# A change to a kernel

A Trainium2 kernel in raw Bass. Each change is traced through the code before it is run; then its result is given, and at the end why.

## The inputs

From the reference program:

~~~python
kernel_name = 'mk_conv_seq_d2_conv_nhwc128_r2_6e53fd'
~~~

The reference program's inputs, by name, type and shape:

~~~text
x: float32 [1, 256, 256, 64]
L0_conv_mask: float32 [1, 256, 256]
L0_conv_ln_w: float32 [64]
L0_conv_ln_b: float32 [64]
L0_conv_W_ap: float32 [64, 64]
L0_conv_b_ap: float32 [64]
L0_conv_W_ag: float32 [64, 64]
L0_conv_b_ag: float32 [64]
L0_conv_W_bp: float32 [64, 64]
L0_conv_b_bp: float32 [64]
L0_conv_W_bg: float32 [64, 64]
L0_conv_b_bg: float32 [64]
L0_conv_W_z: float32 [64, 64]
L0_conv_b_z: float32 [64]
L1_conv_ln1_w: float32 [64]
L1_conv_ln1_b: float32 [64]
L1_conv_left1: float32 [64, 64]
L1_conv_left2: float32 [64, 64]
L1_conv_right1: float32 [64, 64]
L1_conv_right2: float32 [64, 64]
L1_conv_ln2_w: float32 [64]
L1_conv_ln2_b: float32 [64]
L1_conv_out_w: float32 [64, 64]
L1_conv_gate: float32 [64, 64]
~~~

## The kernel

This version passes the check below. Parts that the changes do not touch are left out, as marked.

~~~python
from contextlib import ExitStack
import concourse.bass as bass
from concourse import mybir
F32 = mybir.dt.float32
BF16 = mybir.dt.bfloat16
ALU = mybir.AluOpType
ACT = mybir.ActivationFunctionType
P = 128
C = 64
N = 256
HALVES = N // P
EPS = 1e-5
ROOT_C = C ** 0.5
GUESS = float(0x5f375a86 - (1 << 30) - (1 << 22))
ROOT_FACTOR = 1.5 * ROOT_C
I32 = mybir.dt.int32
COLS = 8
STEPS = P // COLS
GRP = 16
GROUPS = P // GRP
CHUNKS = HALVES * GROUPS
CG = 8
GROUPS_C = C // CG
RING = 4
START = 4
def after(n):
    return START + 1 + n
QUADRANTS = [("z", 0, 0), ("z", 1, 0), ("z", 0, 1), ("z", 1, 1),
             ("x", 0, 0), ("x", 1, 0), ("x", 1, 1), ("x", 0, 1),
             ("p", 1, 1), ("p", 1, 0), ("p", 0, 0), ("p", 0, 1)]
X_BASE, P_BASE, LAST_BASE, M_END = 4 * STEPS, 8 * STEPS, 11 * STEPS, 12 * STEPS
def step(m):
    kind, rh, ch = QUADRANTS[m // STEPS]
    return kind, rh, ch, COLS * (m % STEPS)
def chunk_of(k):
    gens = [(0, "rhs", "col", 0), (0, "lhs", "row", 0), (0, "lhs", "row", 1), (0, "rhs", "col", 1)]
    if k < 4 * CHUNKS:
        layer, op, kind, half = gens[k // CHUNKS]
        i = k % CHUNKS
    elif k < 6 * CHUNKS:
        layer, op, kind, half = 1, ("lhs", "rhs")[k % 2], "row", 1
        i = (k - 4 * CHUNKS) // 2
    else:
        layer, op, kind, half = 1, ("rhs", "lhs")[k // CHUNKS - 6], "row", 0
        i = k % CHUNKS
    return layer, op, kind, half, i % GROUPS, i // GROUPS
DIRECT = CHUNKS
K_END = 8 * CHUNKS
LOAD_OF = {}
# ... lines 50 to 56 left out
FIRST_OF = {}
LAST_OF = {_k: _k for _k in range(DIRECT)}
# ... lines 59 to 61 left out
NEEDS = [2 * CHUNKS, 3 * CHUNKS, 4 * CHUNKS, 4 * CHUNKS, 6 * CHUNKS, 7 * CHUNKS, 8 * CHUNKS, 8 * CHUNKS]
RESTORED = {3: "lhs", 7: "rhs"}
UNITS = 2 * GROUPS_C
Z_LAGS = dict(load=-2, stats=0, centre=1, norm=2, high=2, low=3, turn_x=3, xt=4,
              col=4, store=5, project=4, gates=5, make=6)
X_LAGS = dict(turn=0, turn_out=0, mix=1, load=1, add=2, keep=3, stats=3, centre=5,
              norm=5, high=5, low=6, turn_x=7, xt=7, store=8, project=0, gates=0, make=1)
P_LAGS = dict(stats=-2, centre=0, norm=1, turn=1, turn_out=2, mix=2, spread=-1,
              gate=1, gate_out=3, scale=3, load=3, residual=4, store=5, gate_load=-3, project=0, gates=1, make=1)
LATE_Z_LAGS = dict(Z_LAGS, turn_x=4, xt=5, col=5, store=6)
LAGS = {
    "z": Z_LAGS,
    "last z": LATE_Z_LAGS,
    "z in contraction": LATE_Z_LAGS,
    "second half": dict(LATE_Z_LAGS, project=0, gates=0, make=1, load=-4),
    "x with chunks": X_LAGS,
    "x in contraction": X_LAGS,
# ... lines 79 to 84 left out
def schedule():
    ticks = []
    def tick(phase, m=None, halves=(), unit=None, spill=None):
        ticks.append((phase, m, tuple(halves), unit, spill))
    def contraction(q, steps={}, spills={}):
        for u in range(UNITS):
            tick("z in contraction", steps.get(u), unit=(q, u), spill=spills.get(u))
    for m in range(3 * STEPS):
        tick("z", m, [m])
    for m in range(3 * STEPS, Z_LATE - 2):
        tick("last z", m)
    for i in range(8):
        tick("second half", {3: Z_LATE - 2, 4: Z_LATE - 1}.get(i), [48 + 2 * i, 49 + 2 * i], spill=(0, 0, 0) if i == 6 else None)
    contraction(0, dict(zip((0, 1, 3, 4, 6, 7, 9, 10), range(Z_LATE, 4 * STEPS))),
                {2: (0, 0, 1), 4: (0, 1, 0), 6: (0, 0, 2), 8: (0, 1, 1), 10: (0, 0, 3), 12: (0, 1, 2), 15: (0, 1, 3)})
    for n in range(STEPS):
        tick("x with chunks", X_BASE + n, [64 + 2 * n, 65 + 2 * n])
    contraction(1)
    for n in range(STEPS):
        tick("x with chunks", X_BASE + STEPS + n, [96 + 2 * n, 97 + 2 * n])
    contraction(2)
    for n in range(STEPS):
        tick("x in contraction", X_BASE + 2 * STEPS + n, unit=(3, n))
    for n in range(2 * STEPS):
        tick("x every other tick", X_BASE + 3 * STEPS + n // 2 if n % 2 == 0 else None,
             [128 + 2 * n, 129 + 2 * n], spill=(1, 0, (n - 20) // 3) if n in (20, 23, 26, 29) else None)
    contraction(4, {}, {2 * n: (1, 1, n) for n in range(4)})
    for n in range(STEPS):
        tick("p with chunks", P_BASE + n, [192 + 2 * n, 193 + 2 * n])
    contraction(5)
    for n in range(STEPS):
        tick("p with chunks", P_BASE + STEPS + n, [224 + 2 * n, 225 + 2 * n])
    contraction(6)
    for n in range(STEPS):
        tick("p in contraction", P_BASE + 2 * STEPS + n, unit=(7, n))
    for _ in range(3):
        tick("end")
    for n in range(STEPS):
        tick("p alone", P_BASE + 3 * STEPS + n)
    for _ in range(8):
        tick("end")
    return ticks
Z_LATE = 56
OTHERS_AT = 7
TICKS = schedule()
T_END = len(TICKS)
def due_stages():
    steps, halves, of_half = {}, {}, {}
    for t, (phase, m, hs, _, _) in enumerate(TICKS):
        for stage, lag in LAGS.get(phase, {}).items():
            if stage in ("project", "gates", "make"):
                for h in hs:
                    halves.setdefault((stage, t + lag), []).append(h)
                    of_half[(stage, h)] = t + lag
            elif m is not None:
                steps.setdefault((stage, t + lag), []).append(m)
                of_half[(stage, "step", m)] = t + lag
    return steps, halves, of_half
DUE_STEPS, DUE_HALVES, TICK_OF = due_stages()
def due(stage, t, kinds="zxp"):
    return [m for m in DUE_STEPS.get((stage, t), []) if step(m)[0] in kinds]
def due_halves(stage, t):
    return DUE_HALVES.get((stage, t), [])
def unit_at(t):
    return TICKS[t][3] if 0 <= t < T_END else None
MASK_FIRST, FIRST_MASKS = 22, 3 * C // 4
def first_masks_at(t):
    return range(max(0, t - MASK_FIRST), min(FIRST_MASKS, t - MASK_FIRST + 1))
VECTOR_MASKS = {0: ("lhs", 1, 2), 1: ("lhs", 0, 2), 2: ("rhs", 0, 2)}
EARLY = range(DIRECT + GROUPS, DIRECT + GROUPS + 6)
def ring_before(n):
    return n - 8 if n in (DIRECT + 14, DIRECT + 15) else n - 2
def ring_uses(n):
    return (n - DIRECT) // 2 + 1 - (3 if n >= DIRECT + 14 else 0)
def load_tick(n):
    layer, _, kind, half, group, other = chunk_of(FIRST_OF[n])
    last = 2 * STEPS + STEPS - 1 if n in EARLY else 0
    if kind == "row":
        last = STEPS * (QUADRANTS.index(("z" if layer == 0 else "x", half, other)) + 1) - 1
    else:
        last = X_BASE - 1
    stored = TICK_OF[("store", "step", last)]
    if n in EARLY:
        return stored + (n - EARLY[0]) // 2
    free = TICK_OF[("project", 2 * LAST_OF[ring_before(n)] + 1)]
    return max(stored, free)
LOADS_AT = {}
for _n in sorted(FIRST_OF):
    LOADS_AT.setdefault(load_tick(_n), []).append(_n)
def count_groups():
    groups, before = 0, {}
    for _, _, halves, unit, _ in TICKS:
        for h in halves:
            before[h] = groups
        if unit and unit[1] % 2:
            groups += 1
    return before
GROUPS_BEFORE = count_groups()
def first_after_contraction(h):
    return GROUPS_BEFORE[h] != GROUPS_BEFORE.get(h - 2, 0)
def centre_on_pool(m):
    return m < P_BASE
def triangle_layers(nc, x, mask, ln_w, ln_b, W_ap, b_ap, W_ag, b_ag, W_bp, b_bp, W_bg, b_bg,
# ... lines 188 to 190 left out
    xt_dram = [nc.dram_tensor(f"xt{n}", [HALVES, P, GROUPS, N, GRP], BF16).ap() for n in range(2)]
    xcol_dram = nc.dram_tensor("xcol", [HALVES, P, P, P], BF16).ap()
    x1_dram = nc.dram_tensor("x1", [N, N, C], F32).ap()
    spill_dram = [nc.dram_tensor(f"spill{n}", [P, HALVES, C, P], F32).ap() for n in range(2)]
    with ExitStack() as ctx:
        def sb(name, shape, dt=F32):
            return ctx.enter_context(nc.sbuf_tensor(name, shape, dt))
        def sem(name):
            return ctx.enter_context(nc.semaphore(name))
        operand = {"lhs": sb("lhs", [P, HALVES, C, P]), "rhs": sb("rhs", [P, HALVES, C, P])}
        quad = sb("quad", [P, P, C])
        lhs_0 = operand["lhs"][:, 0].rearrange("p c j -> p (c j)")
        quad_0 = quad[:, :, :].rearrange("p j c -> p (j c)")
        def quadrant(q):
            if q == 3:
                return lhs_0.rearrange("p (c b n) -> p c b n", c=C, b=2)
            if q == 7:
                return quad_0.rearrange("p (g j c) -> p j g c", g=GROUPS_C, c=CG)
            return (quad_0 if q < 4 else lhs_0).rearrange("p (j c) -> p j c", c=C)
        def operand_of(layer, op, kh):
            if layer == 1 and op == "lhs" and kh == 0:
                return quad_0.rearrange("p (c j) -> p c j", j=P)
            return operand[op][:, kh]
        chunk = sb("chunk", [P, 2, P * GRP], BF16)
        sig = sb("sig", [P, 2, C, COLS])
        masks = sb("masks", [P, 2, HALVES, N])
        mask_kj, mask_ki = masks[:, 0], masks[:, 1]
        xin = sb("xin", [P, RING, COLS, C])
        xc = sb("xc", [P, 2, COLS, C])
        split = sb("split", [P, 2, COLS, 2, C], BF16)
        gt = split[:, :, :, :, :].bitcast(F32).rearrange("p b t a c -> p b t (a c)")
        xt = sb("xt", [P, 2, GROUPS, GRP, GRP], BF16)
        gchunk = xt[:, 0].rearrange("p g j r -> p (g j r)")
        gspread = [xt[:, 1].rearrange("p g j r -> p (g j r)"),
# ... lines 225 to 239 left out
        banks = [ctx.enter_context(nc.psum_tensor(f"bank{n}", [P, 2, 512], F32)) for n in range(2)]
        ps_t = ctx.enter_context(nc.psum_tensor("ps_t", [P, COLS // 2, P], F32))
        ps_w = ctx.enter_context(nc.psum_tensor("ps_w", [P, COLS, C], F32))
        ps_x = ctx.enter_context(nc.psum_tensor("ps_x", [P, 2, COLS, P], BF16))
# ... lines 244 to 252 left out
        chunk_landed = [sem(f"chunk_landed{n}") for n in range(2)]
        early_landed = [sem(f"early_landed{n}") for n in range(len(EARLY))]
        gchunk_landed = [sem(f"gchunk_landed{n}") for n in range(2)]
        gate_spread = sem("gate_spread")
# ... lines 257 to 264 left out
        x_turned, xt_done = sem("x_turned"), sem("xt_done")
        projected, gated, made = sem("projected"), sem("gated"), sem("made")
        masked_p, masked_v = sem("masked_p"), sem("masked_v")
        contracted, quad_done = sem("contracted"), sem("quad_done")
        turned, turned_out = sem("turned"), sem("turned_out")
# ... lines 270 to 272 left out
        def centred_by(m):
            return (centred_p, after(m)) if m < P_BASE else (centred_v, after(m - P_BASE))
        def normed_by(m):
            return (normed_v, after(m)) if m < X_BASE else (normed_p, after(m - X_BASE))
        def roots_of(pair):
            if OTHERS_AT + 5 <= 2 * pair < X_BASE:
                return ps_w[:, pair % 2, 0:2 * COLS].rearrange("p (s t) -> p s t", s=2)
            return rstd[:, pair % 2]
        def root_of(m):
            return roots_of(m // 2)[:, m % 2]
        scratch = quad[:, :, :].rearrange("p j c -> p (j c)")
        at = [0]
        def temp(rows, width):
            at[0] += width
            assert at[0] <= 6144
            return scratch[0:rows, at[0] - width:at[0]]
        staged = [scratch[:, 6144 + 512 * n:6144 + 512 * (n + 1)].bitcast(BF16) for n in range(4)]
        sig_staged = [sig[:, n].rearrange("p c t -> p (c t)").bitcast(BF16) for n in range(2)]
        SIG_STAGED = Z_LATE
        def col_buffer(m):
            if m < 2 * STEPS:
                return chunk[:, (m // 2) % 2, P * COLS * (m % 2):P * COLS * (m % 2 + 1)]
            if m < SIG_STAGED:
                return staged[m % 4]
            return sig_staged[m % 2]
        early = [scratch[:, 1024 * n:1024 * (n + 1)].bitcast(BF16) for n in range(len(EARLY))]
        sets = [
            (w_lhs[0], W_ag, W_ap, b_ag, b_ap, 0), (w_rhs[0], W_bg, W_bp, b_bg, b_bp, 0),
# ... lines 301 to 315 left out
        PAIRED = X_BASE + 2 * STEPS + 1
        opair_2 = masks[:, 0].rearrange("p h n -> p (h n)").rearrange("p (n k) -> p n k", k=P)
        def opair_of(m):
            return opair_2 if PAIRED <= m < P_BASE and m % 2 else opair[:, :, :]
        def pairs_of_buffers(m):
            return 2 if PAIRED <= m < P_BASE else 1
        def gchunk_of(w):
            return gchunk if w < CHUNKS else chunk[:, w % 2]
        def column(v):
            return v.rearrange("(c a) -> c a", a=1)
        def row(v):
            return v.rearrange("(a c) -> a c", a=1)
        def set_loads(n):
            dst, wg, wv, bg, bv, layer = sets[n]
            todo = [(raw[n][:, 0:C], wg)]
            if wv is not None:
                todo.append((raw[n][:, C:2 * C], wv))
            if bg is not None:
                todo += [(bias_row[n][:, 0:C], row(bg)), (bias_row[n][:, C:2 * C], row(bv))]
            return todo
        def norm_loads(n):
            w, b = ((ln_w, ln_b), (ln1_w, ln1_b))[n]
            return [(norm_w[n], column(w)), (norm_b[n], column(b))]
        FIRST_SET, OTHER_SETS = 1, (0, 2, 3, 4)
        first_loads = set_loads(FIRST_SET) + norm_loads(0)
        loads = [(mask_kj[:, :, :], mask[0].rearrange("(h p) j -> p h j", p=P))]
        loads += set_loads(0) + norm_loads(1)
        act_loads = set_loads(2) + set_loads(3) + set_loads(4)
        for n, v in enumerate((ln2_w, ln2_b)):
            act_loads += [(ln2[h * C:(h + 1) * C, n:n + 1], column(v)) for h in range(2)]
        act_loads.append((bz, row(b_z).broadcast_to([P, C])))
        loads_diag = [(w_out[n][h * C:(h + 1) * C, h * C:(h + 1) * C], w)
                      for n, w in enumerate((W_z, out_w)) for h in range(2)]
        loads_diag += [(w_pairs[h:P:2, h * C:(h + 1) * C], W_z) for h in range(2)]
        FIRST_LOADED = 16 * len(first_loads)
        LOADED = 16 * (len(loads) + len(act_loads) + len(loads_diag))
        def by_group(columns):
            return columns.rearrange("p (g j r) -> p j g r", g=GROUPS, r=GRP)
        def by_vector(columns):
            return columns.rearrange("p (j g r) -> p j g r", g=GROUPS, r=GRP)
        block = ctx.enter_context(nc.Block())
        @block.sync
        def _(sp):
            for s in x_stored:
                sp.sem_inc(s, 16)
            def load_x(m):
                kind, rh, ch, c0 = step(m)
                sp.wait_ge(*centred_by(m - RING))
                if m - RING >= X_BASE:
                    sp.wait_ge(x_stored[m % RING], 16 * ((m - RING - X_BASE) // RING + 2))
                if m == P_BASE:
                    for n in range(RING):
                        sp.wait_ge(x_stored[n], 16 * (4 * STEPS // RING + 1))
                src = x1_dram if kind == "p" else x3
                sp.dma_start(xin[:, m % RING], src[rh * P:(rh + 1) * P, ch * P + c0:ch * P + c0 + COLS, :]
                             ).then_inc(x_landed[m % RING], 16)
            def load_chunk(n):
                layer, _, kind, half, group, other = chunk_of(FIRST_OF[n])
                if n in EARLY:
                    sp.wait_ge(ready, 2)
# ... lines 376 to 379 left out
                if kind == "row":
                    quadrant = QUADRANTS.index(("z" if layer == 0 else "x", half, other))
                    for b in range(2):
                        sp.wait_ge(xt_stored[b], 16 * 4 * (quadrant + 1))
                    sp.dma_start(dst.rearrange("p (g j r) -> p g j r", g=1, r=GRP),
                                 xt_dram[layer][half, :, group:group + 1, other * P:(other + 1) * P, :]
                                 ).then_inc(landed, 16)
                else:
# ... lines 388 to 392 left out
            def load_gate(m):
                _, rh, ch, c0 = step(m)
                w = (m - P_BASE) // 2
                if w == 0:
                    for b in range(2):
                        sp.wait_ge(xt_stored[b], 16 * 32)
                if w == CHUNKS:
                    sp.wait_ge(projected, after(2 * K_END - 1))
                sp.wait_ge(gate_spread, after(w - 1 if w < CHUNKS else w - 2))
                sp.dma_start(gchunk_of(w).rearrange("p (g j r) -> p g j r", g=GROUPS, r=GRP),
                             xt_dram[1][rh, :, :, ch * P + c0:ch * P + c0 + GRP, :]
                             ).then_inc(gchunk_landed[w % 2], 16)
            def store_x(m):
                _, rh, ch, c0 = step(m)
                sp.wait_ge(added, after(m - X_BASE))
                sp.dma_start(x1_dram[rh * P:(rh + 1) * P, ch * P + c0:ch * P + c0 + COLS, :],
                             xin[:, m % RING]).then_inc(x_stored[m % RING], 16)
            def store_xt(m):
                kind, rh, ch, c0 = step(m)
                pair = m // 2
                sp.wait_ge(xt_done, after(m))
                sp.dma_start(xt_dram[kind == "x"][rh, :, :, ch * P + c0 - COLS:ch * P + c0 + COLS, :],
                             xt[:, pair % 2]).then_inc(xt_stored[pair % 2], 16)
            def store_cols(m):
                _, rh, _, c0 = step(m)
                sp.wait_ge(col_done, after(m))
                sp.dma_start(xcol_dram[rh, :, c0:c0 + COLS, :],
                             col_buffer(m).rearrange("p (j r) -> p j r", r=P)
                             ).then_inc(col_stored[m % 4], 16)
            def store_out(m):
                _, rh, ch, c0 = step(m)
                sp.wait_ge(summed, after(m - P_BASE))
                sp.dma_start(out3[rh * P:(rh + 1) * P, ch * P + c0:ch * P + c0 + COLS, :],
                             xin[:, m % RING]).then_inc(x_stored[m % RING], 16)
            def spill(layer, kh, part):
                if layer == 0:
                    if kh == 0:
                        sp.wait_ge(masked_p, 2 * C // 4 + C // 16 * (part + 1))
                    else:
                        sp.wait_ge(masked_v, UNITS // 4 * (part + 1))
                else:
                    sp.wait_ge(made, after(2 * (NEEDS[4] - (0 if kh else CHUNKS)) - 1))
                cs = slice(C // 4 * part, C // 4 * (part + 1))
                sp.dma_start(spill_dram[layer][:, kh, cs, :],
                             operand["lhs" if layer == 0 else "rhs"][:, kh, cs, :]
                             ).then_inc(spilled[layer][kh], 16)
            def restore(layer, group):
                q = 2 if layer == 0 else 6
                if group == 0:
                    for kh in range(HALVES):
                        sp.wait_ge(spilled[layer][kh], 16 * 4)
                sp.wait_ge(contracted, after(GROUPS_C * q + group))
                cs = slice(CG * group, CG * (group + 1))
                sp.dma_start(operand["lhs" if layer == 0 else "rhs"][:, :, cs, :],
                             spill_dram[layer][:, :, cs, :]).then_inc(restored[group], 16)
            for m in range(RING):
# ... lines 449 to 456 left out
            for t in range(T_END):
# ... lines 458 to 471 left out
                for m in due("gate_load", t):
                    if m % 2 == 0:
                        load_gate(m)
                if TICKS[t][4]:
                    spill(*TICKS[t][4])
                unit = unit_at(t)
                if unit and unit[0] in (2, 6) and unit[1] % 2:
                    restore(0 if unit[0] == 2 else 1, unit[1] // 2)
            for n in range(RING):
                sp.wait_ge(x_stored[n], 16 * (1 + 8 * STEPS // RING))
        @block.gpsimd
        def _(pool):
            g = nc.gpsimd
            for s in (centred_p, summed, normed_p):
                pool.sem_inc(s, START)
            g.memset(ident[:, :], 0.0).then_inc(idents, 1)
            for w in (*w_out, w_pairs):
                last = g.memset(w[:, :], 0.0)
            last.then_inc(zeroed, 1)
            g.memset(ones_b[:, :], 1.0).then_inc(idents, 1)
            pool.wait_ge(idents, 2)
            g.affine_select(out=ident[:, :], in_=ident[:, :], compare_op=ALU.not_equal, fill=1.0,
                            base=0, pattern=[[-1, P]], channel_multiplier=1).then_inc(idents, 1)
            def mask_operand(n):
                kh, c = n // (C // 4) % 2, 4 * (n % (C // 4))
                op, table = ("rhs", mask_kj) if n < 2 * C // 4 else ("lhs", mask_ki)
                if n == 0:
                    pool.wait_ge(ready, 2)
                if c == 0:
                    pool.wait_ge(made, after(CHUNKS * (n // (C // 4) + 1) - 1))
                part = operand[op][:, kh, c:c + 4, :]
                g.tensor_tensor(part, part, table[:, kh, 0:P].unsqueeze(1).broadcast_to([P, 4, P]),
                                ALU.mult).then_inc(masked_p, 1)
            def centre(m):
                h = m % 2
                pool.wait_ge(stats_done, after(m))
                pool.wait_ge(low_done, after(m - 2))
                g.tensor_tensor(xc[:, h, :, 1:], xin[:, m % RING, :, 1:],
                                stats[:, m % 4, :, 1:2].broadcast_to([P, COLS, C - 1]),
                                ALU.subtract).then_inc(centred_p, 1)
            def normalise(m):
                h, lo = m % 2, 0 if m >= P_BASE else 1
                pool.wait_ge(*centred_by(m))
                pool.wait_ge(rooted, after(m // 2))
                g.tensor_tensor(xc[:, h, :, lo:], xc[:, h, :, lo:],
                                root_of(m).unsqueeze(2).broadcast_to([P, COLS, C - lo]),
                                ALU.mult).then_inc(normed_p, 1)
            def add_residual(m):
                pool.wait_ge(scaled, after(m - P_BASE))
                pool.wait_ge(x_landed[m % RING], 16 * (m // RING + 1))
                g.tensor_tensor(xin[:, m % RING], xin[:, m % RING], gt[:, m % 2], ALU.add
                                ).then_inc(summed, 1)
            for t in range(T_END):
                for n in first_masks_at(t):
                    mask_operand(n)
                for m in due("centre", t, "zx"):
                    centre(m)
                for m in due("residual", t):
                    add_residual(m)
                for m in due("norm", t, "xp"):
                    normalise(m)
        @block.scalar
        def _(act):
            a = nc.scalar
            for s in (high_done, xt_done, col_done, gated, quad_done, turned_out, gate_sig,
                      gate_spread):
                act.sem_inc(s, START)
            for dst, src in act_loads:
                act.dma_start(dst, src).then_inc(loaded, 16)
            act.wait_ge(idents, 3)
            def gates(h):
                s = h % 2
                act.wait_ge(projected, after(h))
                act.wait_ge(made, after(h - 2))
                if h in (64, 65):
                    act.wait_ge(col_stored[s], 16 * STEPS // 2)
                    act.wait_ge(col_stored[s + 2], 16 * STEPS // 2)
                v = banks[s][:, :, :].rearrange("p b (t c) -> p c (b t)", c=2 * C)
                a.activation(sig[:, s], v[:, 0:C, :], ACT.Sigmoid).then_inc(gated, 1)
            def high(m):
                h = m % 2
                act.wait_ge(*normed_by(m))
                act.wait_ge(x_turned, after(m - 2))
                a.activation(split[:, h, :, 0, 1:], xc[:, h, :, 1:], ACT.Copy
                             ).then_inc(high_done, 1)
            def turn_out(m):
                o = m - X_BASE
                act.wait_ge(turned, after(o))
                act.wait_ge(mixed, after(o - pairs_of_buffers(m)))
                if m == PAIRED:
                    act.wait_ge(masked_v, 3 * UNITS)
                if m < P_BASE:
                    a.activation(opair_of(m), ps_t[:, :, :], ACT.Copy).then_inc(turned_out, 1)
                else:
                    a.activation(opair_of(m), ps_t[:, :, :], ACT.Identity, scale=ln2[:, 0:1],
                                 bias=ln2[:, 1:2]).then_inc(turned_out, 1)
            def xt_out(m):
                h, pair = m % 2, m // 2
                act.wait_ge(x_turned, after(m))
                if pair >= 2:
                    act.wait_ge(xt_stored[pair % 2], 16 * (pair // 2))
                a.activation(xt[:, pair % 2, :, COLS * h:COLS * (h + 1), :].rearrange("p g j r -> p j g r"),
                             ps_x[:, h].rearrange("p j (g r) -> p j g r", r=GRP), ACT.Copy
                             ).then_inc(xt_done, 1)
            def col_out(m):
                act.wait_ge(x_turned, after(m))
                if m < 2 * STEPS:
                    act.wait_ge(projected, after(m - 4))
                elif m < SIG_STAGED:
                    if m == 2 * STEPS:
                        act.wait_ge(ready, 2)
                    if m - 4 >= 2 * STEPS:
                        act.wait_ge(col_stored[m % 4], 16 * ((m - 4 - 2 * STEPS) // 4 + 1))
                else:
                    act.wait_ge(made, after(2 * NEEDS[0] - 1))
                    if m - 2 >= SIG_STAGED:
                        act.wait_ge(col_stored[(m - 2) % 4], 16 * ((m - 2 - 2 * STEPS) // 4 + 1))
                a.activation(col_buffer(m).rearrange("p (j r) -> p j r", r=P), ps_x[:, m % 2], ACT.Copy
                             ).then_inc(col_done, 1)
            def gate_out(m):
                n, h = m - P_BASE, m % 2
                act.wait_ge(gate_mm, after(n))
                act.wait_ge(summed, after(n - 2))
                if n < 2:
                    act.wait_ge(x_turned, after(P_BASE - 1))
                a.activation(gt[:, h], ps_g[h], ACT.Sigmoid).then_inc(gate_sig, 1)
            def spread_gate(m):
                w = (m - P_BASE) // 2
                act.wait_ge(gchunk_landed[w % 2], 16 * (w // 2 + 1))
                act.wait_ge(gate_mm, after(2 * w - 3))
                if w == 1:
                    act.wait_ge(mixed, after(4 * STEPS - 1))
                a.activation(by_vector(gspread[w % 2]), by_group(gchunk_of(w)), ACT.Copy).then_inc(gate_spread, 1)
            def fill_quadrant(e):
                q, n = e // GROUPS_C, e % GROUPS_C
                if e == 0:
                    for b in range(4):
                        act.wait_ge(col_stored[b], 16 * (SIG_STAGED - 2 * STEPS) // 4)
                if q == 4 and n == 0:
                    act.wait_ge(turned, after(4 * STEPS - 1))
                if q in (5, 6) and n == 0:
                    act.wait_ge(*centred_by(P_BASE + (q - 4) * STEPS - 1))
                act.wait_ge(contracted, after(e))
                src = banks[n % 2][:, :, :].rearrange("p b (c j) -> p (b c) j", j=P)
                if q == 3:
                    dst = quadrant(3)[:, n * CG:(n + 1) * CG]
                    src = src.rearrange("p c (n b) -> p c b n", b=2)
                else:
                    dst = quadrant(7)[:, :, n] if q == 7 else quadrant(q)[:, :, n * CG:(n + 1) * CG]
                    src = src.rearrange("p c j -> p j c")
                a.activation(dst, src, ACT.Copy).then_inc(quad_done, 1)
            for t in range(T_END):
                for m in due("xt", t):
                    xt_out(m)
                for m in due("gate_out", t):
                    gate_out(m)
                unit = unit_at(t - 1)
                if unit and unit[1] % 2:
                    fill_quadrant(GROUPS_C * unit[0] + unit[1] // 2)
                for m in due("col", t):
                    col_out(m)
# ... lines 633 to 642 left out
        def _(dve):
            v = nc.vector
            for s in (stats_done, rooted, centred_v, normed_v, low_done, made, added, scaled):
                dve.sem_inc(s, START)
            chain = [0]
            def link(ins):
                chain[0] += 1
                ins.then_inc(prep_v, 1)
                dve.wait_ge(prep_v, chain[0])
# ... lines 652 to 656 left out
            def prepare_first():
                v.memset(fold, 0.0)
                link(v.memset(put_bias[0], 0.0))
                for h in range(2):
                    last = v.tensor_scalar(fold[:, h * C + 1:(h + 1) * C], ident[0:C, 1:C], ROOT_FACTOR, None,
                                           ALU.mult)
                link(last)
                for h in range(2):
                    v.memset(fold[0:1, h * C + 1:(h + 1) * C], -ROOT_FACTOR)
                dve.wait_ge(first_loaded, FIRST_LOADED)
                v.tensor_copy(put_bias[0][:, 0:1], norm_b[0])
                link(v.tensor_scalar(scaled_w[FIRST_SET], raw[FIRST_SET], norm_w[0], None, ALU.mult))
            def keep_first():
                w = sets[FIRST_SET][0]
                dve.wait_ge(prep_pe, 1)
                link(v.tensor_copy(w[:, 0, :], prep_ps[FIRST_SET]))
                v.tensor_tensor(w[:, 1, :], prep_ps[FIRST_SET], w[:, 0, :], ALU.subtract).then_inc(ready, 1)
            def prepare_others():
                v.memset(put_bias[1], 0.0)
                link(v.memset(bz_rows[:, :], 0.0))
                dve.wait_ge(loaded, LOADED)
                v.tensor_copy(put_bias[1][:, 0:1], norm_b[1])
                for n in OTHER_SETS:
                    last = v.tensor_scalar(scaled_w[n], raw[n], norm_w[sets[n][5]], None, ALU.mult)
                link(last)
            def prepare_bias():
                link(v.tensor_copy(bz_part[0], bz))
                link(v.tensor_tensor(bz_rest[0], bz, bz_part[0], ALU.subtract))
                link(v.tensor_copy(bz_part[1], bz_rest[0]))
                link(v.tensor_tensor(bz_rest[1], bz_rest[0], bz_part[1], ALU.subtract))
                link(v.tensor_copy(bz_part[2], bz_rest[1]))
                for n in range(3):
                    v.tensor_copy(bz_rows[32 * n:32 * n + 1, :], bz_part[n][32 * n:32 * n + 1, :])
            def keep_others():
                dve.wait_ge(prep_pe, 2)
                for n in OTHER_SETS:
                    w = C if sets[n][2] is None else 2 * C
                    v.tensor_copy(sets[n][0][:, 0, :], prep_ps[n][:, 0:w])
                v.tensor_copy(mask_ki[:, 0, :], ps_t[:, 0:2, :].rearrange("p a b -> p (a b)"))
                v.tensor_copy(mask_ki[:, 1, :], ps_t[:, 2:4, :].rearrange("p a b -> p (a b)"))
                link(v.tensor_scalar(ln2[:, 0:1], ln2[:, 0:1], ROOT_FACTOR, None, ALU.mult))
                for n in OTHER_SETS:
                    w = C if sets[n][2] is None else 2 * C
                    last = v.tensor_tensor(sets[n][0][:, 1, :], prep_ps[n][:, 0:w], sets[n][0][:, 0, :],
                                           ALU.subtract)
                last.then_inc(ready, 1)
            def make(h):
                layer, op, kind, half, group, other = chunk_of(h // 2)
                s = h % 2
                if first_after_contraction(h):
                    dve.wait_ge(contracted, after(GROUPS_BEFORE[h] - 1))
                if h // 2 == 2 * CHUNKS:
                    dve.wait_ge(spilled[0][0], 16 * 4)
                if h // 2 == 2 * CHUNKS + GROUPS:
                    dve.wait_ge(spilled[0][1], 16 * 4)
                if h // 2 == 6 * CHUNKS:
                    dve.wait_ge(spilled[1][0], 16 * 4)
                if h // 2 == 6 * CHUNKS + GROUPS:
                    dve.wait_ge(spilled[1][1], 16 * 4)
                dve.wait_ge(gated, after(h))
                if h // 2 == 4 * CHUNKS:
                    dve.wait_ge(turned, after(3 * STEPS - 1))
                dst = operand_of(layer, op, other)[:, :, GRP * group + COLS * s:GRP * group + COLS * (s + 1)]
                ps = banks[s][:, :, :].rearrange("p b (t c) -> p c (b t)", c=2 * C)
                v.tensor_tensor(dst, ps[:, C:2 * C, :], sig[:, s], ALU.mult).then_inc(made, 1)
            def mask_unit(q, u):
                op, low_kh, high_kh = VECTOR_MASKS[q]
                table, half = (mask_ki, P * (q == 1)) if op == "lhs" else (mask_kj, P)
                dve.wait_ge(made, after(2 * NEEDS[q] - 1))
                part = operand[op][:, low_kh:high_kh, CG // 2 * u:CG // 2 * (u + 1), :]
                v.tensor_tensor(part, part, table[:, low_kh:high_kh, half:half + P].unsqueeze(2).broadcast_to(
                    [P, high_kh - low_kh, CG // 2, P]), ALU.mult).then_inc(masked_v, 1)
            def statistics(m):
                kind, _, _, c0 = step(m)
                dve.wait_ge(*centred_by(m - 4))
                dve.wait_ge(rooted, after(m // 2 - 2))
                if kind == "z":
                    dve.wait_ge(x_landed[m % RING], 16 * (m // RING + 1))
                if kind == "x":
                    dve.wait_ge(added, after(m - X_BASE))
                if kind == "p":
                    dve.wait_ge(quad_done, after(GROUPS_C * (5 + (m - P_BASE) // STEPS) - 1))
                for c in range(0, COLS, 2):
                    if m >= LAST_BASE:
                        src = quadrant(7)[:, c0 + c:c0 + c + 2].rearrange("p a g c -> p g c a")
                    elif kind == "p":
                        src = quadrant(4)[:, c0 + c:c0 + c + 2].rearrange("p a c -> p c a")
                    else:
                        src = xin[:, m % RING, c:c + 2, :].rearrange("p a c -> p c a")
                    last = v.bn_stats(stats[:, m % 4, c:c + 2, :].rearrange("p a s -> p (a s)"), src)
                    if c == COLS - 2:
                        last.then_inc(stats_done, 1)
                    root_in_gap()
            unfinished = []
            def root(pair, n):
                before = 8 * pair
                if n == 0:
                    dve.wait_ge(rooted, after(pair - 1))
                    dve.wait_ge(stats_done, after(2 * pair + 1))
                    v.tensor_scalar(minus_var[:, :, :], stats[:, 2 * (pair % 2):2 * (pair % 2) + 2, :, 2],
                                    C * EPS, -0.5, ALU.add, ALU.mult).then_inc(newton, 1)
                if n == 1:
                    dve.wait_ge(newton, before + 1)
                    v.tensor_scalar(guess[:, :, :].bitcast(I32), minus_var[:, :, :].bitcast(I32),
                                    -0.5, GUESS, ALU.mult, ALU.add).then_inc(newton, 1)
                if n in (2, 6):
                    dve.wait_ge(newton, before + n)
                    v.tensor_tensor(term[:, :, :], guess[:, :, :], guess[:, :, :], ALU.mult).then_inc(newton, 1)
                if n == 3:
                    dve.wait_ge(newton, before + 3)
                    v.tensor_tensor(term[:, :, :], term[:, :, :], minus_var[:, :, :], ALU.mult).then_inc(newton, 1)
                if n == 4:
                    dve.wait_ge(newton, before + 4)
                    v.scalar_tensor_tensor(term[:, :, :], term[:, :, :], 5 / 3, term[:, :, :], ALU.add, ALU.mult
                                           ).then_inc(newton, 1)
                if n == 5:
                    dve.wait_ge(newton, before + 5)
                    v.scalar_tensor_tensor(guess[:, :, :], term[:, :, :], 1.25, guess[:, :, :], ALU.add, ALU.mult
                                           ).then_inc(newton, 1)
                if n == 7:
                    dve.wait_ge(newton, before + 7)
                    v.scalar_tensor_tensor(term[:, :, :], term[:, :, :], 2.25, minus_var[:, :, :], ALU.mult, ALU.mult
                                           ).then_inc(newton, 1)
                if n == 8:
                    dve.wait_ge(newton, before + 8)
                    dve.wait_ge(*normed_by(2 * pair - 3))
                    v.scalar_tensor_tensor(roots_of(pair), term[:, :, :], 1.5, guess[:, :, :], ALU.add, ALU.mult
                                           ).then_inc(rooted, 1)
            def root_in_gap():
                if unfinished:
                    pair, n = unfinished.pop()
                    root(pair, n)
                    if n < 8:
                        unfinished.append((pair, n + 1))
            def add(m):
                dve.wait_ge(mixed, after(m - X_BASE))
                dve.wait_ge(x_landed[m % RING], 16 * (m // RING + 1))
                v.tensor_tensor(xin[:, m % RING], xin[:, m % RING], ps_w[:, :, :], ALU.add
                                ).then_inc(added, 1)
            def normalise(m):
                h = m % 2
                dve.wait_ge(*centred_by(m))
                dve.wait_ge(rooted, after(m // 2))
                v.tensor_tensor(xc[:, h, :, 1:], xc[:, h, :, 1:],
                                root_of(m).unsqueeze(2).broadcast_to([P, COLS, C - 1]),
                                ALU.mult).then_inc(normed_v, 1)
            def centre(m):
                h, c0 = m % 2, step(m)[3]
                if m - 2 >= P_BASE:
                    dve.wait_ge(turned, after(m - X_BASE - 2))
                else:
                    dve.wait_ge(low_done, after(m - 2))
                dve.wait_ge(stats_done, after(m))
                mean = stats[:, m % 4, :, 1:2]
                if m >= LAST_BASE:
                    v.tensor_tensor(xc[:, h].rearrange("p t (g c) -> p t g c", c=CG), quadrant(7)[:, c0:c0 + COLS],
                                    mean.unsqueeze(3).broadcast_to([P, COLS, GROUPS_C, CG]),
                                    ALU.subtract).then_inc(centred_v, 1)
                else:
                    v.tensor_tensor(xc[:, h], quadrant(4)[:, c0:c0 + COLS], mean.broadcast_to([P, COLS, C]),
                                    ALU.subtract).then_inc(centred_v, 1)
            def low(m):
                h = m % 2
                dve.wait_ge(high_done, after(m))
                v.tensor_tensor(split[:, h, :, 1, 1:], xc[:, h, :, 1:], split[:, h, :, 0, 1:],
                                ALU.subtract).then_inc(low_done, 1)
            def scale(m):
                n, h = m - P_BASE, m % 2
                dve.wait_ge(gate_sig, after(n))
                dve.wait_ge(mixed, after(m - X_BASE))
                v.tensor_tensor(gt[:, h], ps_w[:, :, :], gt[:, h], ALU.mult).then_inc(scaled, 1)
            for t in range(T_END):
                halves = due_halves("make", t)
                begun_earlier = list(unfinished)
                root_in_gap()
                for h in halves[:-1]:
                    make(h)
                    root_in_gap()
                for m in due("stats", t):
                    statistics(m)
                    while unfinished:
                        root_in_gap()
                    if m % 2:
                        unfinished.append((m // 2, 0))
                        root_in_gap()
                for h in halves[-1:]:
                    make(h)
                    root_in_gap()
                unit = unit_at(t)
                if unit and unit[0] in VECTOR_MASKS:
                    mask_unit(*unit)
                    root_in_gap()
                for m in due("scale", t):
                    scale(m)
                    root_in_gap()
                for m in due("low", t, "z"):
                    low(m)
                    root_in_gap()
                for m in due("norm", t, "z"):
                    while unfinished and unfinished[0][0] == m // 2:
                        root_in_gap()
                    normalise(m)
                    root_in_gap()
                for m in due("centre", t, "p"):
                    centre(m)
                    root_in_gap()
                for m in due("add", t):
                    add(m)
                    root_in_gap()
                while begun_earlier and unfinished and unfinished[0][0] == begun_earlier[0][0]:
                    root_in_gap()
                for m in due("low", t, "x"):
                    low(m)
                    root_in_gap()
                if t == 1:
                    prepare_first()
# ... lines 873 to 881 left out
        def _(pe):
# ... lines 883 to 886 left out
            def prepare(n):
                w = C if sets[n][2] is None else 2 * C
                dst = prep_ps[n][:, 0:w]
                mm(dst, fold, scaled_w[n], start=True, stop=False)
                last = mm(dst, put_bias[sets[n][5]], raw[n], start=False, stop=sets[n][3] is None)
                if sets[n][3] is not None:
                    last = mm(dst, ident[0:1, :], bias_row[n], start=False, stop=True)
                return last
            def prepare_first():
                pe.wait_ge(prep_v, 3)
                pe.wait_ge(first_loaded, FIRST_LOADED)
                prepare(FIRST_SET).then_inc(prep_pe, 1)
            def prepare_others():
                pe.wait_ge(prep_v, 6)
                pe.wait_ge(loaded, LOADED)
                for n in OTHER_SETS:
                    prepare(n)
                for kh in range(HALVES):
                    for ih in range(HALVES):
                        last = nc.tensor.transpose(ps_t[:, 2 * kh + ih, :],
                                                   mask_kj[:, ih, kh * P:(kh + 1) * P], ident[:, :])
                last.then_inc(prep_pe, 1)
            def project(h):
                k, s = h // 2, h % 2
                layer, op, kind, half, group, other = chunk_of(k)
                if h == 0:
                    pe.wait_ge(ready, 1)
# ... lines 914 to 918 left out
                else:
# ... lines 920 to 923 left out
                    else:
                        pe.wait_ge(chunk_landed[n % 2], 16 * ring_uses(n))
                        buf = chunk[:, n % 2]
                pe.wait_ge(made, after(h - 2))
                if first_after_contraction(h):
                    pe.wait_ge(quad_done, after(GROUPS_BEFORE[h] - 2 + s))
                w = (w_lhs if op == "lhs" else w_rhs)[layer]
                ps = banks[s][:, :, :].rearrange("p b (t c) -> p (b t) c", c=2 * C)
                for n in range(COLS):
                    vec = COLS * s + n
                    if kind == "row":
                        x_vec = buf.rearrange("p (j r) -> p j r", r=GRP)[:, :, vec]
                    else:
                        x_vec = buf.rearrange("p (j r) -> p j r", r=P)[:, vec, :]
                    mm(ps[:, n, :], x_vec, w[:, 0, :], start=True, stop=False)
                    last = mm(ps[:, n, :], x_vec, w[:, 1, :], start=False, stop=True)
                last.then_inc(projected, 1)
            def contract(q, u):
                e, part = GROUPS_C * q + u // 2, u % 2
                if u == 0:
                    pe.wait_ge(made, after(2 * NEEDS[q] - 1))
                if q == 0:
                    pe.wait_ge(masked_p, FIRST_MASKS - UNITS + u + 1)
                if q in VECTOR_MASKS:
                    pe.wait_ge(masked_v, UNITS * q + u + 1)
                if part == 0:
                    if q in RESTORED:
                        pe.wait_ge(restored[u // 2], 16 * (1 + q // 4))
                    pe.wait_ge(quad_done, after(e - 2))
                bank = banks[(u // 2) % 2][:, :, :].rearrange("p b (c j) -> p (b c) j", j=P)
                for n in range(CG // 2 * part, CG // 2 * (part + 1)):
                    c = u // 2 * CG + n
                    for kh in range(HALVES):
                        last = mm(bank[:, n], operand_of(q // 4, "lhs", kh)[:, c, :], operand["rhs"][:, kh, c, :],
                                  start=kh == 0, stop=kh == HALVES - 1)
                if part == 1:
                    last.then_inc(contracted, 1)
            def turn(m):
                o, c0 = m - X_BASE, step(m)[3]
                pe.wait_ge(turned_out, after(o - 1))
                if m < P_BASE:
                    pe.wait_ge(quad_done, after(GROUPS_C * (o // STEPS + 1) - 1))
                    if o < 3 * STEPS:
                        src = quadrant(0)[:, c0:c0 + COLS].rearrange("p (a b) c -> p a (b c)", b=2)
                    else:
                        src = quadrant(3)[:, :, :, c0 // 2:c0 // 2 + COLS // 2].rearrange("p c b n -> p n (c b)")
# ... lines 970 to 975 left out
            def mix(m):
# ... lines 977 to 979 left out
                if m < P_BASE:
# ... lines 981 to 983 left out
                    mm(ps_w[:, :, :], ones_b[:, :],
                       bz_rows[:, :].unsqueeze(1).broadcast_to([P, COLS, C]), start=True, stop=True)
                else:
                    layer, w = 1, w_out[1]
# ... lines 988 to 993 left out
            def turn_x(m):
                h = m % 2
                pe.wait_ge(low_done, after(m))
                pe.wait_ge(xt_done, after(m - 2))
                pe.wait_ge(col_done, after(min(m - 2, X_BASE - 1)))
                for n in range(COLS):
                    last = nc.tensor.transpose(ps_x[:, h, n, :],
                                               split[:, h, n].rearrange("p a c -> p (a c)"),
                                               ident_b[:, :])
                last.then_inc(x_turned, 1)
            def gate_product(m):
                n, h = m - P_BASE, m % 2
                if n < 2:
                    pe.wait_ge(xt_done, after(P_BASE - 1))
                pe.wait_ge(gate_spread, after(n // 2))
                pe.wait_ge(gate_sig, after(n - 2))
                for c in range(COLS):
                    x_vec = gspread[(n // 2) % 2].rearrange("p (j r) -> p j r", r=P)[:, COLS * h + c, :]
                    mm(ps_g[h][:, c, :], x_vec, w_gate[:, 0, :], start=True, stop=False)
                    last = mm(ps_g[h][:, c, :], x_vec, w_gate[:, 1, :], start=False, stop=True)
                last.then_inc(gate_mm, 1)
            for t in range(T_END):
                for m in due("turn_x", t):
                    turn_x(m)
                for m in due("gate", t):
                    gate_product(m)
                if unit_at(t):
                    contract(*unit_at(t))
                for h in due_halves("project", t):
                    project(h)
# ... lines 1024 to 1033 left out
_INS = ['x', 'L0_conv_mask', 'L0_conv_ln_w', 'L0_conv_ln_b', 'L0_conv_W_ap', 'L0_conv_b_ap',
# ... lines 1035 to 1038 left out
_OUTS = [((1, 256, 256, 64), 'float32')]
def kernel(**inputs):
# ... lines 1041 to 1046 left out
    for name in _INS:
        a = _np.ascontiguousarray(inputs[name])
        arrays[f"in_{name}_dram"] = a
        args.append(nc.dram_tensor(f"in_{name}_dram", a.shape, _mybir.dt.from_np(a.dtype), kind="ExternalInput").ap())
    for i, (shape, dtype) in enumerate(_OUTS):
        dt = _mybir.dt.from_np(_np.dtype(dtype))
        args.append(nc.dram_tensor(f"out_{i}_dram", shape, dt, kind="ExternalOutput").ap())
    triangle_layers(nc, *args)
    r = _run(nc, [arrays], core_ids=[0])
    got = tuple(r.results[0][f"out_{i}_dram"] for i in range(len(_OUTS)))
    return got[0]
~~~

## The check

Each version is built for the chip and then run in the instruction-level simulator with its race detector on. The run must end, and the outputs must be finite and agree with the reference within bounds. A version can fail by a data race, a semaphore race, a deadlock, NaN or inf, wrong values, a read of memory that it has not written, or a refusal by the build. The simulator fills memory that was never written with NaN and refuses most reads of bytes that still belong to an earlier tile.

## Change 1, to the kernel above

~~~diff
--- before.py
+++ after.py
@@ -128,6 +128,8 @@
 OTHERS_AT = 7
 TICKS = schedule()
 T_END = len(TICKS)
+LATER_MASKS = {unit[0]: t - 7 for t, (_, _, _, unit, _) in enumerate(TICKS)
+               if unit and unit[0] in (1, 2) and unit[1] == 0}
 def due_stages():
     steps, halves, of_half = {}, {}, {}
     for t, (phase, m, hs, _, _) in enumerate(TICKS):
@@ -147,10 +149,12 @@
     return DUE_HALVES.get((stage, t), [])
 def unit_at(t):
     return TICKS[t][3] if 0 <= t < T_END else None
+def later_masks_at(t):
+    return [(q, t - LATER_MASKS[q]) for q in (1, 2) if 0 <= t - LATER_MASKS[q] < UNITS]
 MASK_FIRST, FIRST_MASKS = 22, 3 * C // 4
 def first_masks_at(t):
     return range(max(0, t - MASK_FIRST), min(FIRST_MASKS, t - MASK_FIRST + 1))
-VECTOR_MASKS = {0: ("lhs", 1, 2), 1: ("lhs", 0, 2), 2: ("rhs", 0, 2)}
+VECTOR_MASKS = {0: "lhs", 1: "lhs", 2: "rhs"}
 EARLY = range(DIRECT + GROUPS, DIRECT + GROUPS + 6)
 def ring_before(n):
     return n - 8 if n in (DIRECT + 14, DIRECT + 15) else n - 2
@@ -502,6 +506,14 @@
                 part = operand[op][:, kh, c:c + 4, :]
                 g.tensor_tensor(part, part, table[:, kh, 0:P].unsqueeze(1).broadcast_to([P, 4, P]),
                                 ALU.mult).then_inc(masked_p, 1)
+            def mask_later(q, u):
+                op = VECTOR_MASKS[q]
+                table, half = (mask_ki, P * (q == 1)) if op == "lhs" else (mask_kj, P)
+                if u == 0:
+                    pool.wait_ge(made, after(2 * (NEEDS[q] - GROUPS) - 1))
+                part = operand[op][:, 0, CG // 2 * u:CG // 2 * (u + 1), :]
+                g.tensor_tensor(part, part, table[:, 0, half:half + P].unsqueeze(1).broadcast_to(
+                    [P, CG // 2, P]), ALU.mult).then_inc(masked_p, 1)
             def centre(m):
                 h = m % 2
                 pool.wait_ge(stats_done, after(m))
@@ -530,6 +542,8 @@
                     add_residual(m)
                 for m in due("norm", t, "xp"):
                     normalise(m)
+                for q, u in later_masks_at(t):
+                    mask_later(q, u)
         @block.scalar
         def _(act):
             a = nc.scalar
@@ -560,6 +574,7 @@
                 act.wait_ge(mixed, after(o - pairs_of_buffers(m)))
                 if m == PAIRED:
                     act.wait_ge(masked_v, 3 * UNITS)
+                    act.wait_ge(masked_p, FIRST_MASKS + 2 * UNITS)
                 if m < P_BASE:
                     a.activation(opair_of(m), ps_t[:, :, :], ACT.Copy).then_inc(turned_out, 1)
                 else:
@@ -720,12 +735,12 @@
                 ps = banks[s][:, :, :].rearrange("p b (t c) -> p c (b t)", c=2 * C)
                 v.tensor_tensor(dst, ps[:, C:2 * C, :], sig[:, s], ALU.mult).then_inc(made, 1)
             def mask_unit(q, u):
-                op, low_kh, high_kh = VECTOR_MASKS[q]
+                op = VECTOR_MASKS[q]
                 table, half = (mask_ki, P * (q == 1)) if op == "lhs" else (mask_kj, P)
                 dve.wait_ge(made, after(2 * NEEDS[q] - 1))
-                part = operand[op][:, low_kh:high_kh, CG // 2 * u:CG // 2 * (u + 1), :]
-                v.tensor_tensor(part, part, table[:, low_kh:high_kh, half:half + P].unsqueeze(2).broadcast_to(
-                    [P, high_kh - low_kh, CG // 2, P]), ALU.mult).then_inc(masked_v, 1)
+                part = operand[op][:, 1, CG // 2 * u:CG // 2 * (u + 1), :]
+                v.tensor_tensor(part, part, table[:, 1, half:half + P].unsqueeze(1).broadcast_to(
+                    [P, CG // 2, P]), ALU.mult).then_inc(masked_v, 1)
             def statistics(m):
                 kind, _, _, c0 = step(m)
                 dve.wait_ge(*centred_by(m - 4))
@@ -829,8 +844,13 @@
                 halves = due_halves("make", t)
                 begun_earlier = list(unfinished)
                 root_in_gap()
-                for h in halves[:-1]:
+                unit = unit_at(t)
+                ahead = halves if unit else halves[:-1]
+                for h in ahead:
                     make(h)
+                    root_in_gap()
+                if unit and unit[0] in VECTOR_MASKS:
+                    mask_unit(*unit)
                     root_in_gap()
                 for m in due("stats", t):
                     statistics(m)
@@ -839,12 +859,8 @@
                     if m % 2:
                         unfinished.append((m // 2, 0))
                         root_in_gap()
-                for h in halves[-1:]:
+                for h in halves[len(ahead):]:
                     make(h)
-                    root_in_gap()
-                unit = unit_at(t)
-                if unit and unit[0] in VECTOR_MASKS:
-                    mask_unit(*unit)
                     root_in_gap()
                 for m in due("scale", t):
                     scale(m)
@@ -942,9 +958,8 @@
                 e, part = GROUPS_C * q + u // 2, u % 2
                 if u == 0:
                     pe.wait_ge(made, after(2 * NEEDS[q] - 1))
-                if q == 0:
-                    pe.wait_ge(masked_p, FIRST_MASKS - UNITS + u + 1)
                 if q in VECTOR_MASKS:
+                    pe.wait_ge(masked_p, FIRST_MASKS - UNITS + UNITS * q + u + 1)
                     pe.wait_ge(masked_v, UNITS * q + u + 1)
                 if part == 0:
                     if q in RESTORED:
~~~

### Trace

1. Hunks in diff order.
   - `LATER_MASKS`: start ticks for q=1 and q=2, seven ticks before unit 0.
   - `later_masks_at`, and `VECTOR_MASKS` reduced to operand names.
   - Pool `mask_later`: masks `operand[op][:, 0]` in place, increments `masked_p`.
   - Pool loop: the call comes after `normalise`.
   - ACT `turn_out` at `PAIRED`: one more wait, on `masked_p`.
   - DVE `mask_unit`: only kh=1, 3-D shapes.
   - DVE loop: in unit ticks all `make`s and `mask_unit` come before `statistics`.
   - PE `contract`: the `masked_p` wait extends to q=1 and q=2.

2. Tick numbers. "z" takes 48 ticks and "last z" runs m=48..53, six ticks. "second half" is ticks 54..61 and contraction 0 is 62..77. x with chunks is 78..93 and contraction 1 is 94..109. x with chunks is 110..125 and contraction 2 is 126..141. So `LATER_MASKS = {1: 87, 2: 119}`. Each runs 16 ticks: 87..102 and 119..134. `first_masks_at` covers ticks 22..69, so the three runs never overlap and Pool issues them in order.

3. Counts of `masked_p`. The first 48 come from `mask_operand`: n=0..31 is rhs, n=32..47 is lhs kh=0. Then q=1 gives 49..64 and q=2 gives 65..80. PE waits for `FIRST_MASKS - UNITS + UNITS * q + u + 1`. For q=0, u=0 that is 33 and for u=15 it is 48, the old formula. For q=1 it is 49 at u=0 and 64 at u=15; for q=2 it is 65 to 80. Each equals the count after that unit's mask. Only Pool increments the semaphore in the printed lines, from one FIFO queue. `spill` for layer 0, kh 0 waits for 36, 40, 44 and 48, all still reached by the same early masks.

4. Does Pool mask kh=0 before it is complete? `chunk_of` gives other = i // GROUPS, so the first eight chunks of a generation are kh=0. For q=1 these are chunks 32..39, halves 64..79. The wait is `made, after(2 * (NEEDS[q] - GROUPS) - 1)` = after(2*40-1) = after(79). For q=2 they are chunks 48..55 and the wait is after(111). Both are exactly the last half of kh=0. Later units issue behind that wait on the same queue, and DVE's later makes (80..95, 112..127) write kh=1. Disjoint.

5. Could the Pool write overtake a reader of the old bytes? For lhs kh=0 those readers are contraction 0 and the spill. `make(64)` waits for `contracted` after(7) through `first_after_contraction`, and chunk 32 waits for `spilled[0][0]` at 64. Pool follows make 79, hence both. For rhs, `GROUPS_BEFORE[96]` is 16, so `make(96)` waits for after(15), the end of contraction 1. Pool follows make 111. Ordered.

6. After the write: PE reads after the step 3 waits. `restore(0, group)` overwrites lhs after `contracted` after(16+group), which PE reaches only past its q=1 and q=2 waits. Layer-1 makes into rhs and lhs begin at h=128, after contraction 3. No writer of those bytes relies on `masked_v` alone for kh=0, except the table reuse, taken next.

7. Tables. `opair_2` aliases `masks[:, 0]`, which is mask_kj, now also read by Pool for q=2. ACT at `PAIRED` adds `masked_p, FIRST_MASKS + 2 * UNITS` = 80, the final count, beside `masked_v` 48. The turn_out for PAIRED has lag 0, in unit (3,1), tick 143; Pool's last mask is at tick 134, so no cycle. The writes of mask_kj by DMA and mask_ki by DVE precede `ready` 2, which Pool waited for at n=0.

8. Values and shapes. The old q=1 mask used `mask_ki[:, kh, 128:256]` and q=2 used `mask_kj[:, kh, 128:256]`. Pool uses index 0 and DVE index 1 with the same halves; q=0 on DVE keeps half 0 and kh=1. `part` is [128, 4, 128] and the table slice [128, 128] becomes [128, 1, 128], then is broadcast to [128, 4, 128]. With CG // 2 = 4 channels, 16 units cover 64. Both operands are fp32 in SBUF, legal for GpSimd here; the Trainium skill bars it from PSUM. Every partition's element is read and written by its own core, so the cross-core Pool hazard does not arise.

9. Can Pool's new wait deadlock? At tick 87 it waits for make 79. Halves 78, 79 belong to tick 85 (n=7), and `make` lag 1 puts them at DVE tick 86. Before `make(79)` DVE runs statistics at tick 86, which needs `centred_by(m - 4)`; that centre is at Pool tick 84 (lag 5 against 3, four steps earlier). `low` for x needs a norm one tick back. So DVE up to its tick 86 needs only Pool work before tick 87. For q=2 the distance is the same: make 111 at tick 118, Pool at 119. PE unit u at tick 94+u needs Pool's tick 87+u, also earlier. No cycle.

10. The DVE reorder. At tick 62 the makes 62 and 63 are due; at 94, makes 94 and 95; at 126, makes 126 and 127. Make(63) formerly followed statistics. Its `gated` comes from ACT at tick 61, and PE's project at tick 61 needs made(61), DVE tick 61. Does any ACT work of tick 61 need DVE's statistics of tick 62? `high` needs a norm of its own tick, whose stats are two ticks back. No. The `mask_unit` wait made(2*NEEDS-1) is met by the makes just issued: 63, 95, 127, all in `ahead`. No wait disappears with the moved block.

11. More `root_in_gap` calls now fall before statistics. Could step n=8 wait for a later instruction? It needs `normed_by(2 * pair - 3)`. Root of a pair starts at tick T, the stats of m=2*pair+1. In z, norm of m-4 is at or before T-2; in x also T-2 on Pool; in p, T-1. All earlier. Contraction 0's sparse steps (ticks 62, 63, 65, ...) only widen this. Each newton step after the first still waits for `newton`, and the first for `rooted` and `stats_done`, so no same-engine read loses its wait. `statistics` still flushes before a new pair is appended, so only one pair is open.

12. Empty lists: with no unit and no halves, `halves[:-1]` and `halves[0:]` are both empty. For one or two halves without a unit the remainder is the last half, as before. In layer-1 unit ticks (contractions 4 to 6) the final makes also move ahead of statistics. For contractions 5 and 6 p's stats lag of -2 puts none at the first unit tick. The lags of "x every other tick" and "p with chunks" are left out, as are parts of `root`, `turn`, `mix` and `project`; the printed gates-before-make order gives no cycle.

13. Weighing: the riskiest access is Pool's in-place write of kh=0 while DVE still makes kh=1; it is closed by the `made` after(79) and after(111) waits in front and `masked_p` 49..80 behind. The table reuse is closed by the wait for 80. No fault was found; the forecast is a pass, with the remaining doubt in the lines left out.

Verdict before the run: it passes the check (chance of passing: 90 in 100).

### Result

The version passed the check.

## Why change 1 passed

A near version deadlocked:

~~~text
DeadlockException: Deadlock detected!
simulate(): machine quiescent with 8 timeline(s) still parked — deadlock:
  Core 0: DVE waits for an instruction of its own.
  Core 0: DVE is stuck at I-6640 (TensorTensor, kernel.py:742): made (Sem159) is 66 and must be >= 68. DVE I-6642 (TensorTensor, kernel.py:736) would add 1, but comes 1 instruction after this wait, on the same engine; 193 more instructions would add to it.
  Core 0: PL is stuck at I-1820 (EventSemaphore, just before kernel.py:521): stats_done (Sem146) is 60 and must be >= 61. DVE I-6649 (BNStats, kernel.py:761) would add 1, but comes 6 instructions after I-6640, where DVE is stuck; 135 more instructions would add to it.
[cut]
~~~

From that version to this one:

~~~diff
--- before.py
+++ after.py
@@ -846,9 +846,10 @@
                 root_in_gap()
                 unit = unit_at(t)
+                ahead = halves if unit else halves[:-1]
+                for h in ahead:
+                    make(h)
+                    root_in_gap()
                 if unit and unit[0] in VECTOR_MASKS:
                     mask_unit(*unit)
-                    root_in_gap()
-                for h in halves[:-1]:
-                    make(h)
                     root_in_gap()
                 for m in due("stats", t):
@@ -859,5 +860,5 @@
                         unfinished.append((m // 2, 0))
                         root_in_gap()
-                for h in halves[-1:]:
+                for h in halves[len(ahead):]:
                     make(h)
                     root_in_gap()
~~~

The riskiest move is `mask_unit` going ahead of `statistics` on DVE. Its wait, `made, after(2 * NEEDS[q] - 1)`, is met by makes on that same in-order queue. For q=0 the value is 4 + 1 + 63 = 68, so halves 62 and 63 must already be made. Both are due in tick 62, the first unit tick. Before the change `mask_unit` stood after both make loops. Now `ahead = halves if unit else halves[:-1]` issues both makes first, and `halves[len(ahead):]` is then empty.

The near version called `mask_unit` first. It stopped with `made` at 66, which is the 4 of `START` plus halves 0 to 61. The wait at I-6640 needs 68, while I-6642, likely `make(62)`, stands behind it; half 63 stood after `statistics`. Pool's wait for `stats_done` 61 is after(56), likely `centre(56)`, whose statistics were queued behind the stuck instruction.

The rule comes from the code and the message: a wait on an in-order queue must not need an increment issued later on that queue.

The new Pool writes are bounded too: after(79) and after(111) in front, `masked_p` 49 to 80 at `contract`, and 80 before `opair_2` reuses `mask_kj`.

The trace in hindsight. The forecast was right. Step 10 decided it: the wait is "met by the makes just issued: 63, 95, 127, all in `ahead`", which is exactly what the near version lacked. Most ticks, counts and waits recompute as stated. One remark is false: step 12 counts `root` among the functions with parts left out, but `root` is printed whole; the forecast does not rest on it.

Step 12 rested on left-out lines: the lags of "p with chunks" and "x every other tick", and the call of `gates` in the ACT loop, whose "printed gates-before-make order" can be read from the lags and from the waits in `gates` and `make`. Step 10 tested only `gated` and `high` among ACT's work. The pass settles these doubts about deadlock for the simulator; no chip run is shown.

To carry over. When a block that waits on a semaphore is moved earlier on an in-order engine, compute the awaited value at the first trip and check that every increment that same engine must supply is issued before it, including the last item of a split loop.
